# A change to a kernel

A Trainium2 kernel in raw Bass. Each change is traced through the code before it is run; then its result is given, and at the end why.

## The kernel

This version passes the check below. Parts that the changes do not touch are left out, as marked.

~~~python
from contextlib import ExitStack
import concourse.bass as bass
from concourse import mybir
F32 = mybir.dt.float32
F32R = mybir.dt.float32r
BF16 = mybir.dt.bfloat16
I32 = mybir.dt.int32
U8 = mybir.dt.uint8
ALU = mybir.AluOpType
ACT = mybir.ActivationFunctionType
AX = mybir.AxisListType.X
P = 128
NEG = -1.0e30
EPS = 1e-5
HG = 4
SLOTS = 6
Q_RUNS = ((0, 0, 3), (3, 0, 2), (5, 0, 1))
K_RUNS = ((0, 0, 3), (3, 1, 2), (5, 2, 1))
# ... lines 19 to 21 left out
def program(nc, x, ctx_t, mask_t, Wq, bq, Wk_t, bk, Wv_t, bv, Wo_t, bo, W_cross, shift_w, gate,
            xWq, xWk, xWv, xWo, gate_t, up_t, down_t, out):
    B, S, D = x.shape
    S2 = ctx_t.shape[2]
    H, HD = W_cross.shape[0], W_cross.shape[1]
    MS = shift_w.shape[1]
    HID = gate_t.shape[1]
    KT = D // P
# ... lines 30 to 32 left out
    G = B * H // HG
    GB = H // HG
    HP = P // HD
    SK = 80
# ... lines 37 to 39 left out
    VW = 2 * HD
    VC = HD + 1
    NKT = S // P
    NB = 3
    SCALE = float(HD) ** -0.5
    WSCALE = 1.0 / 127.0
    NCH = B * S // CH
    DT = S * H // P
    assert (D, HD, S, S2 <= SK, HG * VW, NCH) == (256, 16, 1024, True, P, 2 * B)
# ... lines 49 to 51 left out
    vs = dram("vs", (G, P, NKT, VC * HG), F32)
# ... lines 53 to 55 left out
    od2 = dram("od2", (G, HG, 2, HD, S), F32)
    rdn2 = dram("rdn2", (G * HG, S), F32)
# ... lines 58 to 60 left out
    with root:
# ... lines 62 to 64 left out
        def sem(name):
            return root.enter_context(nc.semaphore(name))
        def sems(name, n):
            return [sem(f"{name}{i}") for i in range(n)]
        bank = [root.enter_context(nc.psum_tensor(f"bank{i}", [P, 512], F32)) for i in range(8)]
# ... lines 70 to 89 left out
        vx = sb(root, "vx", [SK, B, H, VW])
        NSUM = J + 7
        def moments(v, s_sum, c, src, stat, mom, ve, sign=1.0):
            for j in range(J):
                nc.vector.bn_stats(stat[:, j], src[:, j]).then_inc(s_sum, 1)
# ... lines 95 to 105 left out
        def cut_products(dst, terms):
            n = 0
            for a, b in terms:
                for i, j in ((0, 0), (0, 1), (1, 0)):
                    mm = nc.tensor.matmul(dst, a[:, i], b[:, j], start=(n == 0), stop=(n == 3 * len(terms) - 1))
                    n += 1
            return mm
# ... lines 113 to 194 left out
        def qkv_sync(sp):
# ... lines 196 to 215 left out
            for dst, src in ((wo, Wo_t), (xwq, xWq), (xwo, xWo)):
                sp.dma_start(dst[:], src.rearrange("(t p) n -> p t n", p=P)).then_inc(s_later, 16)
# ... lines 218 to 245 left out
        def qkv_gpsimd(g):
# ... lines 247 to 268 left out
            nc.gpsimd.memset(vx[:], 0.0).then_inc(s_con, 1)
            g.wait_ge(s_con, 2)
            nc.gpsimd.memset(vx[0:S2, :, :, HD:VW], 1.0).then_inc(s_con, 1)
# ... lines 272 to 397 left out
        def qkv_scalar(a):
# ... lines 399 to 430 left out
            for i in range(2):
                a.wait_ge(s_cx, KT + i + 1)
                nc.scalar.activation(vx[0:S2, 2 * i:2 * i + 2, :, 0:HD],
# ... lines 434 to 462 left out
        def qkv_tensor(t):
# ... lines 464 to 471 left out
            def values(c, w):
                need(t, s_ve, 2 * (c - 1) + w + 1)
                if c == 0:
                    t.wait_ge(s_kp, 3 * KT)
                for i in range(2):
                    tok = slice((2 * w + i) * P, (2 * w + i + 1) * P)
                    m = cut_products(bank[VB[w]][:, i * D:(i + 1) * D],
                                     [(xnt[:, c % 2, :, k, tok], wv[:, :, k]) for k in range(KT)])
                m.then_inc(s_vm, 1)
# ... lines 481 to 509 left out
            for c in range(NCH):
# ... lines 511 to 522 left out
                values(c, 0)
                values(c, 1)
            t.wait_ge(s_xt, KT * NCH)
            t.wait_ge(s_r, 4 * (NCH - 1) + 1)
        def self_plan():
            mx_units, st_units, sets = [], [], []
            for half in range(2):
                for r in range(4):
                    if half:
                        mx_units += [(half, 1, r, h, 1, 0, 512, False) for h in range(HG)]
                    hb = HG // (r + 1)
                    mx_units += [(half, 2 * half, r, h, hb, half * 512, (r + 1) * P, True)
                                 for h in range(0, HG, hb)]
            for half in range(2):
                for kt in range(4 * half + 4):
                    diag = kt >= 4 * half
# ... lines 539 to 541 left out
                    first = len(st_units)
                    st_units += [(half, kt, h, hb, q0, n, diag) for h in range(0, HG, hb)]
                    sets.append((half, kt, first, len(st_units), kt == 0, kt == 4 * half + 3, q0, n, hb))
# ... lines 545 to 547 left out
        n_half = sum(1 for m in mx_units if m[0] == 0)
# ... lines 549 to 553 left out
        NMX = len(ring)
        NPS, LAG, LATE = 16, 3, 3
        MXB, STB, PVB = (0, 1, 2), (3, 4, 5), (6, 7)
        NMB, NSB = len(MXB), len(STB)
        plan, at = [], 0
        for u in range(NST):
# ... lines 560 to 565 left out
            plan += [("r", n, 1) for n in range(at, upto)]
            at = upto
# ... lines 568 to 582 left out
        NLD = 2 * len(Q_RUNS) + len(K_RUNS) + 1
# ... lines 584 to 596 left out
        def load_self(eng, g):
# ... lines 598 to 603 left out
            for slot, first, number in Q_RUNS:
                for c in range(2):
                    eng.dma_start(stq[n][HD * slot:HD * (slot + number), c],
                                  qk3[0, b, i // 2, first:first + number, :, c * 512:(c + 1) * 512]
                                  .rearrange("c (r h) s -> (c r) h s", h=HP)[:, heads]).then_inc(ld[n], 16)
            for slot, first, number in K_RUNS:
                eng.dma_start(stk[n][HD * slot:HD * (slot + number)],
                              qk3[1, b, i // 2, first:first + number]
                              .rearrange("c (r h) s -> (c r) h s", h=HP)[:, heads]).then_inc(ld[n], 16)
            eng.dma_start(va[n][:].rearrange("p n d h -> p n (d h)"), vs[g]).then_inc(ld[n], 16)
        def self_sync(sp):
            def maxima(g, c):
                sp.wait_ge(s_mxe, g * NMX + ring.index(("t", c)) + 1)
                sp.dma_start(stq[g % NB][R:RM, c].rearrange("a h q -> a (h q)"),
                             mrow[:, g % 2, c]).then_inc(md[g % 2][c], 16)
            def store(g):
                b, i = g // GB, g % GB
                sp.wait_ge(s_u, 2 * g + 2)
                for h in range(HG):
                    row = HD * (HG * (i % 2) + h)
                    sp.dma_start(oall[row:row + HD, b, i // 2],
                                 u_out[h * VW:h * VW + HD, g % 2]).then_inc(us[g % 2], 16)
                rows = S // DT * HG
                sp.dma_start(den[rows * i:rows * (i + 1), b],
                             u_out[HD:P:VW, g % 2].rearrange("a (c t) -> a c t", t=DT)).then_inc(us[g % 2], 16)
            maxima(0, 0)
            for g in range(G):
                maxima(g, 1)
                if g:
                    store(g - 1)
                    if g + NB - 1 < G:
                        sp.wait_ge(s_pv, g * NST)
                        load_self(sp, g + NB - 1)
                if g + 1 < G:
                    maxima(g + 1, 0)
# ... lines 639 to 643 left out
            store(G - 1)
# ... lines 645 to 651 left out
        def self_vector(v, first):
            def item(g, n):
                kind, m = ring[n]
                N = g * NMX + n
                src = bank[MXB[N % NMB]]
                v.wait_ge(s_mxf, N + 1)
                if kind == "t":
                    nc.vector.tensor_copy(mrow[:, g % 2, m], src[0:32, 0:P // 2].bitcast(BF16)).then_inc(s_mxe, 1)
                    return
                half, k, r, h0, hb, _, w, _ = mx_units[m]
                nc.vector.tensor_reduce(pm[:, k, h0:h0 + hb, r],
                                        src[:, 0:hb * w].rearrange("p (h w) -> p h w", h=hb),
                                        AX, ALU.max).then_inc(s_mxe, 1)
                if m == n_half - 1 or m == len(mx_units) - 1:
                    parts_of_max(g, half, N)
            def parts_of_max(g, c, N):
                v.wait_ge(s_mxe, N + 1)
# ... lines 669 to 676 left out
            if first:
# ... lines 678 to 680 left out
            for g in range(G):
                item(g, NMX - 1)
                if g + 1 < G:
# ... lines 684 to 689 left out
        def self_scalar(a):
            def outputs(g, c):
# ... lines 692 to 694 left out
                nc.scalar.activation(u_out[:, g % 2, c * 512:(c + 1) * 512], bank[PVB[c]][:],
# ... lines 696 to 698 left out
            for g in range(G):
                for u, (half, kt, h0, hb, q0, n, diag) in enumerate(st_units):
                    U = g * NST + u
# ... lines 702 to 709 left out
            outputs(G - 1, 1)
        def self_tensor(t, first):
            def maxima(g, n):
                i, N = g % NB, g * NMX + n
                kind, m = ring[n]
                dst = bank[MXB[N % NMB]]
                if n == 0:
                    t.wait_ge(ld[i], 16 * NLD * (g // NB + 1))
                need(t, s_mxe, N + 1 - NMB)
                if kind == "t":
                    t.wait_ge(s_mt, 2 * g + m + 1)
                    nc.tensor.transpose(dst[0:32, 0:P // 2].bitcast(BF16),
                                        mt[:, m].rearrange("p t m -> p (t m)"), identb[:]).then_inc(s_mxf, 1)
                    return
                half, k, r, h0, hb, k0, w, diag = mx_units[m]
                for h in range(hb):
                    mm = nc.tensor.matmul(dst[:, h * w:(h + 1) * w],
                                          stq[i][0:R, half, h0 + h, r * P:(r + 1) * P],
                                          stk[i][0:R, h0 + h, k0:k0 + w],
                                          start=(h == 0), stop=not diag, skip_group_check=True)
                if diag:
                    mm = nc.tensor.matmul(dst[:, 0:hb * w].rearrange("p (h w) -> p h w", h=hb)[:, :, w - P:w],
                                          identb[:], tri_q[:, 0:hb], start=False, stop=True, skip_group_check=True)
                mm.then_inc(s_mxf, 1)
            def scores(g, u):
                i, U = g % NB, g * NST + u
                half, kt, h0, hb, q0, n, diag = st_units[u]
                if g < NB and u == 0:
                    t.wait_ge(s_set[g], 16)
                if u == 0 or u == half_end[0]:
                    t.wait_ge(md[g % 2][half], 16 * (g // 2 + 1))
                need(t, s_ex, U + 1 - NSB)
                dst = bank[STB[U % NSB]]
                for h in range(hb):
                    mm = nc.tensor.matmul(dst[:, h * n:(h + 1) * n],
                                          stk[i][0:RM, h0 + h, kt * P:(kt + 1) * P], stq[i][0:RM, half, h0 + h, q0:q0 + n],
                                          start=(h == 0), stop=not diag, skip_group_check=True)
                if diag:
                    mm = nc.tensor.matmul(dst[:, 0:hb * n].rearrange("p (h n) -> p h n", h=hb)[:, :, 0:P],
                                          identb[:], tri_k[:, 0:hb], start=False, stop=True, skip_group_check=True)
                mm.then_inc(s_st, 1)
            def products(g, s):
                half, kt, first, end, fresh, last, q0, n, hb = sets[s]
                if fresh:
                    need(t, s_u, 2 * g + half - 1)
                t.wait_ge(s_ex, g * NST + end)
                for h in range(HG):
                    mm = nc.tensor.matmul(bank[PVB[half]][h * VW:h * VW + VC, q0:512], va[g % NB][:, kt, :, h],
                                          prob[:, (g * NST + first + h // hb) % NPS, (h % hb) * n:(h % hb + 1) * n],
                                          start=fresh, stop=last)
                mm.then_inc(s_pv, end - first)
            if first:
                for n in range(NMX - 1):
                    maxima(0, n)
# ... lines 764 to 766 left out
            for g in range(G):
                for what, which, ahead in plan:
                    if g == G - 1 and what == "s" and which in EARLY:
                        if which == min(EARLY):
                            t.wait_ge(s_mxe, G * NMX)
# ... lines 772 to 776 left out
                    elif what == "r" and g + ahead < G:
                        maxima(g + ahead, which)
            for s in range(len(sets)):
                if joint_end[s] - 1 > NST - 1 - LAG:
                    products(G - 1, s)
# ... lines 782 to 785 left out
        s_on = sem("c_on")
        s_pj = sem("c_pj")
        s_x1 = sem("c_x1_")
# ... lines 789 to 796 left out
        cs_r = sem("c_r")
# ... lines 798 to 800 left out
        OB, QB, BB, EB = (0, 1), (4, 5), (6, 7), 2
# ... lines 802 to 823 left out
        def spread(t, c, k):
# ... lines 825 to 827 left out
            need(t, s_on, n if c < N_EARLY else n - 1)
            nc.tensor.matmul(bank[EB if c < N_EARLY else BB[k]][:], sel[:, k], rd[:, b, u * CH:(u + 1) * CH],
                             start=True, stop=True).then_inc(s_bc, 1)
        def quotients(v, c, k):
# ... lines 832 to 834 left out
            nc.vector.tensor_tensor(o, bank[EB if c < N_EARLY else BB[k]][:], o, ALU.mult).then_inc(s_on, 1)
        def project2(t, c):
            t.wait_ge(s_on, KT * (c + 1))
            for w in range(2):
                need(t, s_x1, 2 * (c - 1) + w + 1)
                for i in range(2):
                    for k in range(KT):
                        mm = nc.tensor.matmul(bank[OB[w]][:, i * D:(i + 1) * D],
                                              oall[:, c // 2, k, (c % 2) * CH + (2 * w + i) * P:(c % 2) * CH + (2 * w + i + 1) * P], wo[:, k],
                                              start=(k == 0), stop=(k == KT - 1))
                mm.then_inc(s_pj, 1)
        def sums2(v, c):
            u = c % 3
            v.wait_ge(s_xb, J * (c + 1))
            for w in range(2):
                v.wait_ge(s_pj, 2 * c + w + 1)
                x_ = xres[:, c, 2 * w:2 * w + 2].rearrange("p j d -> p (j d)")
                nc.vector.tensor_tensor(x_, bank[OB[w]][:], x_, ALU.add).then_inc(s_x1, 1)
            v.wait_ge(s_x1, 2 * c + 2)
# ... lines 854 to 857 left out
            g.wait_ge(cs_sum, NSUM * (c + 1))
            need(g, cs_xn, J * (c - 2))
            nc.gpsimd.tensor_tensor(crstd[:, u], cve[:, u], mhalf[:], ALU.pow).then_inc(cs_pow, 1)
            g.wait_ge(cs_pow, c + 1)
            nc.gpsimd.tensor_tensor(cneg[:, u], cmom[:, u, 0], crstd[:, u], ALU.mult).then_inc(cs_nm, 1)
        self_early = {}
        def early(at, fn):
            self_early[at] = fn
        early(8, lambda t: spread(t, 0, 0))
        early(10, lambda t: spread(t, 0, 1))
        early(13, lambda t: project2(t, 0))
        early(15, lambda t: spread(t, 1, 0))
        early(18, lambda t: spread(t, 1, 1))
        early(22, lambda t: project2(t, 1))
        early(26, lambda t: spread(t, 2, 0))
        early(30, lambda t: spread(t, 2, 1))
        EARLY = self_early
        def mid_early_vector(v):
            for c in range(2):
                for k in range(KT):
                    quotients(v, c, k)
                sums2(v, c)
            for k in range(KT):
                quotients(v, 2, k)
        def mid_sync(sp):
            def store_queries(c, n):
                b, u = c // 2, c % 2
                sp.wait_ge(cs_lo, KT * c + n + 1)
                sp.dma_start(xq3[b, n, :, :, u * CH:(u + 1) * CH].rearrange("c p s -> p c s"),
                             cparts[:, u, n]).then_inc(cso[u], 16)
            load_keys(sp)
# ... lines 889 to 894 stand in the diff
                    load_later(sp)
                if c in (3, 4, 5):
# ... lines 897 to 902 stand in the diff
            def low(c, n):
                g.wait_ge(cs_m, KT * c + n + 1)
                nc.gpsimd.tensor_tensor(cparts[:, c % 2, n, 2], crest[:, n], cparts[:, c % 2, n, 1],
                                        ALU.subtract).then_inc(cs_lo, 1)
            power2(g, 2)
            for c in range(NCH):
                for n in range(KT):
                    low(c, n)
                if c + 3 < NCH:
                    power2(g, c + 3)
            g.wait_ge(cs_lo, KT * NCH)
        def mid_vector(v):
            def split(c, n):
                v.wait_ge(cs_hi, KT * c + n + 1)
                need(v, cs_lo, KT * (c - 1) + n + 1)
                nc.vector.scalar_tensor_tensor(crest[:, n], bank[QB[n]][:], SCALE, cparts[:, c % 2, n, 0],
                                               ALU.mult, ALU.subtract).then_inc(cs_r, 1)
            for k in range(KT):
                quotients(v, 3, k)
# ... lines 922 to 928 stand in the diff
                if c + 3 < NCH:
                    sums2(v, c + 3)
                if c == 0:
                    shares(v, B - 1)
        def mid_scalar(a):
            def normalise(c):
                a.wait_ge(cs_nm, c + 1)
                need(a, cs_tr, KT * (c - 1))
                for j in range(J):
                    nc.scalar.activation(cxn[:, c % 2, j], xres[:, c, j], ACT.Identity,
                                         scale=crstd[:, c % 3, j:j + 1],
                                         bias=cneg[:, c % 3, j:j + 1]).then_inc(cs_xn, 1)
            def turned(c):
                need(a, cs_q, KT * (c - 1))
                for k in range(KT):
                    a.wait_ge(cs_tr, KT * c + k + 1)
                    nc.scalar.activation(cxnt[:, c % 2, k], bank[TB2[k]][:], ACT.Identity).then_inc(cs_xt, 1)
            def middle(c, n):
                a.wait_ge(cs_r, KT * c + n + 1)
                nc.scalar.activation(cparts[:, c % 2, n, 1], crest[:, n], ACT.Identity).then_inc(cs_m, 1)
            normalise(0)
            normalise(1)
            turned(0)
            for c in range(NCH):
                need(a, cso[c % 2], 16 * KT * (c // 2))
                for n in range(KT):
                    a.wait_ge(cs_q, KT * c + n + 1)
                    nc.scalar.activation(cparts[:, c % 2, n, 0], bank[QB[n]][:], ACT.Identity, scale=SCALE).then_inc(cs_hi, 1)
                if c + 1 < NCH:
                    turned(c + 1)
                if c + 2 < NCH:
                    normalise(c + 2)
                for n in range(KT):
# ... lines 962 to 967 stand in the diff
                for k in range(KT):
                    need(t, cs_xt, KT * (c - 1) + k + 1)
                    for j in range(J):
                        mm = nc.tensor.transpose(bank[TB2[k]][:, j * P:(j + 1) * P],
                                                 cxn[:, c % 2, j, k * P:(k + 1) * P], ident[:])
                    mm.then_inc(cs_tr, 1)
            project2(t, 2)
            turn(0)
            t.wait_ge(s_u, 2 * G)
            for k in range(KT):
                spread(t, 3, k)
            for c in range(NCH):
                t.wait_ge(cs_xt, KT * (c + 1))
                for n in range(KT):
                    need(t, cs_r, KT * (c - 1) + n + 1)
                    for k in range(KT):
# ... lines 984 to 998 stand in the diff
        NMX2, NST2, NPS2, LAG2, AHEAD, LATE2 = len(ring2), 2 * HG, 8, 3, 2, 2
        plan2, at = [], 0
        for u in range(NST2):
            plan2.append(("s", u, 0))
            if u == LATE2:
                plan2.append(("r", NMX2 - 1, AHEAD - 1))
            plan2 += [("p", half, -1) for half in range(2) if HG * (half + 1) - 1 == NST2 + u - LAG2]
            plan2 += [("p", half, 0) for half in range(2) if HG * (half + 1) - 1 == u - LAG2]
# ... lines 1007 to 1012 stand in the diff
        s_mk = sem("d_mk")
        xs_set = sem("d_set")
        xs_mxf = sem("d_mxf")
        xs_mxe = sem("d_mxe")
        xs_cmb = sem("d_cmb")
        xs_mt = sem("d_mt")
        xmd = [sems(f"d_md{i}", 2) for i in range(2)]
        xs_st = sem("d_st")
        xs_ex = sem("d_ex")
        xs_pv = sem("d_pv")
        xs_u = sem("d_u")
        xus = sems("d_us", 2)
        s_iw = sems("d_iw", 3)
        NPC, PW = 4, KT * HID // 4
        s_ff = sem("d_ff")
        s_fl = sem("d_fl")
        def load_keys(sp):
            sp.wait_ge(s_u, 2 * G)
            for slot, first, number in K_RUNS:
                for o in range(KT):
                    sp.dma_start(xstk[HD * slot:HD * (slot + number), o * HP:(o + 1) * HP]
                                 .rearrange("p h b s -> p h (b s)"),
                                 xk3[o, first:first + number].rearrange("c (r h) s -> (c r) h s", h=HP)).then_inc(s_kx, 16)
            sp.dma_start(mku[0:S2], mask_t).then_inc(s_mu, 16)
        def load_later(sp):
            sp.wait_ge(s_pad, 2)
            sp.dma_start(mk[S2:MR].rearrange("p b s -> p (b s)").rearrange("p (n s) -> p n s", s=512),
                         ones[S2:MR, None, :].to_broadcast([MR - S2, B * S // 512, 512])).then_inc(xs_set, 16)
            sp.dma_start(xstk[R:RM].rearrange("p h b s -> p (h b s)").rearrange("p (n s) -> p n s", s=512),
                         minus[:, None, :].to_broadcast([2, H * B * SK // 512, 512])).then_inc(xs_set, 16)
        def load_weight(sp, n):
            if n == 2:
                sp.wait_ge(s_fl, NPC)
            src = (gate_t, up_t, down_t)[n]
            sp.dma_start(iw[:, n % 2].rearrange("p (t n) -> p t n", n=src.shape[1]),
                         src.rearrange("(t p) n -> p t n", p=P)).then_inc(s_iw[n], 16)
        def piece(w, j):
            return w.rearrange("p t n -> p (t n)")[:, j * PW:(j + 1) * PW]
        def ffn_weight_high(a, x):
            n, j = x // NPC, x % NPC
            a.wait_ge(s_iw[n], 16)
            i = iw[:, n % 2, j * PW:(j + 1) * PW]
            nc.scalar.activation(i.bitcast(F32), i, ACT.Identity, scale=WSCALE).then_inc(s_ff, 1)
            a.wait_ge(s_ff, 2 * x + 1)
            nc.scalar.activation(piece((wg, wu, wd)[n][:, 0], j), i.bitcast(F32), ACT.Identity).then_inc(s_ff, 1)
        def ffn_weight_low(g, x):
            n, j = x // NPC, x % NPC
            w = (wg, wu, wd)[n]
            g.wait_ge(s_ff, 2 * x + 2)
            nc.gpsimd.tensor_tensor(piece(w[:, 1], j), iw[:, n % 2, j * PW:(j + 1) * PW].bitcast(F32),
                                    piece(w[:, 0], j).bitcast(F32), ALU.subtract).then_inc(s_fl, 1)
        def masks(a):
            a.wait_ge(s_mu, 16)
            nc.scalar.activation(mk[0:S2], mku[0:S2], ACT.Identity).then_inc(s_mk, 1)
        def load_cross(sp, g):
            b, i = g // GB, g % GB
            for slot, first, number in Q_RUNS:
                for c in range(2):
                    sp.dma_start(xstq[i][HD * slot:HD * (slot + number), c],
# ... lines 1072 to 1078 stand in the diff
                             xmrow[:, g % 2, c]).then_inc(xmd[g % 2][c], 16)
# ... lines 1080 to 1089 stand in the diff
                    need(sp, xs_st, g * NST2)
                    load_cross(sp, g + GB - 1)
                if g + 1 < G:
                    maxima(g + 1, 1)
                if g:
                    store(g - 1)
                if g + AHEAD < G:
                    maxima(g + AHEAD, 0)
                if g < 2:
                    load_weight(sp, g)
                if g == 6:
                    load_weight(sp, 2)
                b = g // GB - 1
                if b >= 0 and g % GB == 1:
                    for w in range(2):
                        sp.wait_ge(xus[w], 16 * 2 * (b + 1))
                    load_den2(sp, b)
                if b >= 0 and g % GB == 2:
                    store_inverse(sp, b)
                if 7 <= g < 7 + 2 * KT:
                    load_ffn(sp, (g - 7) // KT, [(g - 7) % KT])
            store(G - 1)
        def cross_gpsimd(g):
            for x in range(3 * NPC):
                ffn_weight_low(g, x)
# ... lines 1115 to 1125 stand in the diff
                    return
                half, r = m // 4, m % 4
                nc.vector.tensor_reduce(xpm[:, half, :, r], src[:, 0:HG * SK].rearrange("p (h w) -> p h w", h=HG),
                                        AX, ALU.max).then_inc(xs_mxe, 1)
                if r == 3:
                    v.wait_ge(xs_mxe, N + 1)
                    top = xpm[:, half].rearrange("p h r -> p (h r)")
# ... lines 1133 to 1140 stand in the diff
                if g + 1 < G:
                    item(g + 1, NMX2 - 1)
                if g + AHEAD < G:
                    for n in range(NMX2 - 1):
                        item(g + AHEAD, n)
                b = g // GB - 1
                if b >= 0 and g % GB == 1:
                    inverse(v, b)
            sums3(v, 0)
            normalise3(v, 0)
        def cross_scalar(a):
            def outputs(g, c):
# ... lines 1153 to 1159 stand in the diff
                    U = g * NST2 + u
                    a.wait_ge(xs_st, U + 1)
                    need(a, xs_pv, U + 1 - NPS2)
                    nc.scalar.activation(xprob[:, U % NPS2], bank[STB[U % NSB]][0:SK, :], ACT.Exp).then_inc(xs_ex, 1)
                    if u == NST2 - 1:
                        outputs(g, 0)
                    if g and u == LAG2:
                        outputs(g - 1, 1)
# ... lines 1168 to 1178 stand in the diff
                if kind == "t":
                    t.wait_ge(xs_mt, 2 * g + m + 1)
                    nc.tensor.transpose(dst[0:32, 0:P // 2].bitcast(BF16),
                                        xmt[:, m].rearrange("p t m -> p (t m)"), identb[:]).then_inc(xs_mxf, 1)
                    return
                for h in range(HG):
                    nc.tensor.matmul(dst[:, h * SK:(h + 1) * SK], xstq[i][0:R, m // 4, h, m % 4 * P:(m % 4 + 1) * P],
                                     xstk[0:R, i * HG + h, b], start=(h == 0), stop=False, skip_group_check=True)
                nc.tensor.matmul(dst[:, 0:HG * SK], mk[:, b, m * P:(m + 1) * P], negid[:].rearrange("k h l -> k (h l)"),
                                 start=False, stop=True, skip_group_check=True).then_inc(xs_mxf, 1)
            def scores(g, u):
                i, b, U = g % GB, g // GB, g * NST2 + u
                half, h = u // HG, u % HG
                if h == 0:
                    t.wait_ge(xmd[g % 2][half], 16 * (g // 2 + 1))
                need(t, xs_ex, U + 1 - NSB)
                dst = bank[STB[U % NSB]]
                q = slice(half * 512, half * 512 + 512)
                at = (i * HG + h) * B * SK + b * SK
                cols = min(P, H * B * SK - at)
                nc.tensor.matmul(dst[0:cols, :], xstk[:].rearrange("p h b s -> p (h b s)")[0:RM, at:at + cols],
                                 xstq[i][0:RM, half, h], start=True, stop=False, skip_group_check=True)
                nc.tensor.matmul(dst[0:cols, :], negid[:].rearrange("k h l -> k (h l)")[:, 0:cols], mk[:, b, q],
                                 start=False, stop=True, skip_group_check=True).then_inc(xs_st, 1)
            def products(g, half):
                i, b = g % GB, g // GB
# ... lines 1205 to 1218 stand in the diff
                for what, which, ahead in plan2:
                    if g == G - 1 and what == "s" and which == NST2 - 3:
                        t.wait_ge(xs_mxe, G * NMX2)
                        project3(t, 0)
                    if what == "s":
                        scores(g, which)
                    elif what == "p" and g + ahead >= 0:
                        products(g + ahead, which)
                    elif what == "r" and g + ahead < G:
                        maxima(g + ahead, which)
            for half in range(2):
                if HG * (half + 1) - 1 > NST2 - 1 - LAG2:
                    products(G - 1, half)
        eld = sems("e_ld", 2)
        s_den2 = sem("e_den")
        s_rd2 = sem("e_rd")
        s_inv = sem("e_inv")
        es_on = sem("e_on")
        es_op = sem("e_op")
        es_x2 = sem("e_x2_")
        es_sum = sem("e_sum")
        es_pow = sem("e_pow")
        es_xn = sem("e_xn_")
        es_tr = sem("e_tr")
        es_xh = sem("e_xh")
        es_xt = sem("e_xt")
        es_gu = sem("e_gu")
        es_sg = sem("e_sg_")
        es_h = sem("e_h")
        es_hh = sem("e_hh")
        es_hl = sem("e_hl")
# ... lines 1250 to 1261 left out
        def load_ffn(sp, c, ks=range(KT)):
# ... lines 1263 to 1292 left out
        def project3(t, c):
            t.wait_ge(es_on, c + 1)
            for w in range(2):
                need(t, es_yo, 2 * (c - 2) + w + 1)
                for i in range(2):
                    for k in range(KT):
                        mm = nc.tensor.matmul(bank[OB[w]][:, i * D:(i + 1) * D],
                                              oin2[:, c % 2, k, (2 * w + i) * P:(2 * w + i + 1) * P], xwo[:, k],
                                              start=(k == 0), stop=(k == KT - 1))
                mm.then_inc(es_op, 1)
        def ffn_sync(sp):
            for w in range(2):
                sp.wait_ge(xus[w], 16 * (G // 2))
# ... lines 1306 to 1334 left out
        def ffn_vector(v):
# ... lines 1336 to 1352 left out
            for c in range(NCH):
# ... lines 1354 to 1368 left out
                if c == 0:
                    for w in range(2):
                        v.wait_ge(xus[w], 16 * (G // 2))
# ... lines 1372 to 1393 left out
                if more:
                    turned(c + 1)
                silu(c, HT - 1)
                if more:
                    silu(c + 1, 0)
                    silu(c + 1, 1)
        def ffn_tensor(t):
            def turn(c):
                t.wait_ge(es_xn, J * (c + 1))
                for k in range(KT):
                    need(t, es_xt, KT * (c - 1) + k + 1)
                    for j in range(J):
                        mm = nc.tensor.transpose(bank[TB2[k]][:, j * P:(j + 1) * P],
                                                 exn[:, c % 2, j, k * P:(k + 1) * P], ident[:])
                    mm.then_inc(es_tr, 1)
            def gate_up(c, h):
                if h == 0:
                    t.wait_ge(es_xt, KT * (c + 1))
                need(t, es_h, HT * c + h - 1)
                for w_, o in ((wg, 4), (wu, 5)):
                    mm = cut_products(bank[o + 2 * (h % 2)][:],
                                      [(w_[:, :, k, h * P:(h + 1) * P], exnt[:, c % 2, :, k]) for k in range(KT)])
                mm.then_inc(es_gu, 1)
            def down(c):
                t.wait_ge(es_hl, HT * (c + 1))
                if c + 1 < NCH:
                    t.wait_ge(es_x2, 2 * (c + 1) + 2)
                for w in range(2):
                    for i in range(2):
                        tok = slice((2 * w + i) * P, (2 * w + i + 1) * P)
                        mm = cut_products(bank[OB[w]][:, i * D:(i + 1) * D],
# ... lines 1425 to 1430 stand in the diff
            for c in range(NCH):
                more = c + 1 < NCH
                if more:
                    project3(t, c + 1)
                for h in range(2, HT - 1):
                    gate_up(c, h)
                if more:
                    turn(c + 1)
                gate_up(c, HT - 1)
                if more:
                    gate_up(c + 1, 0)
                    gate_up(c + 1, 1)
                down(c)
        qkv.close()
        keep = root.enter_context(ExitStack())
        oall = sb(keep, "oall", [P, B, KT, S])
        rd = sb(keep, "rd", [3 * H, B, S], BF16)
        den = sb(keep, "den", [P, B, DT])
        r3 = sb(keep, "r3", [P, 2, 3, DT], BF16)
        cstat = sb(keep, "c_stat", [P, 3, J, 6])
        cmom = sb(keep, "c_mom", [P, 3, 6, J])
        cve = sb(keep, "c_ve", [P, 3, J])
        crstd = sb(keep, "c_rstd", [P, 3, J])
        cneg = sb(keep, "c_neg", [P, 3, J])
        self_left = root.enter_context(ExitStack())
        place_self(self_left, NB - 2)
        prob = sb(self_left, "prob", [P, NPS, 512])
        u_out = sb(self_left, "u_out", [P, 2, S])
        self_left.close()
        self_right.close()
        mid_only = root.enter_context(ExitStack())
# ... lines 1462 to 1477 left out
        ffn_left = root.enter_context(ExitStack())
        oin2 = sb(ffn_left, "oin2", [P, 2, KT, CH])
        din2 = sb(ffn_left, "din2", [P, 2, KT, CH])
        den2 = sb(ffn_left, "den2", [P, B, DT])
        estat = sb(ffn_left, "e_stat", [P, 2, J, 6])
        emom = sb(ffn_left, "e_mom", [P, 2, 6, J])
        eve = sb(ffn_left, "e_ve", [P, 2, J])
        erstd = sb(ffn_left, "e_rstd", [P, 2, J])
        exn = sb(ffn_left, "e_xn", [P, 2, J, D])
        wg = sb(ffn_left, "wg", [P, 2, KT, HID], F32R)
        wu = sb(ffn_left, "wu", [P, 2, KT, HID], F32R)
        wd = sb(ffn_left, "wd", [P, 2, HT, D], F32R)
        cross_left = root.enter_context(ExitStack())
        xu = sb(cross_left, "xu", [P, 2, S])
        iw = sb(cross_left, "iw", [P, 2, KT * HID], I32)
        xprob = sb(cross_left, "xprob", [SK, NPS2, 512])
        xstq.append(sb(cross_left, f"xstq{GB - 1}", [P, 2, HG, 512], BF16))
        cross_left.close()
        cross.close()
        last = root.enter_context(ExitStack())
        yo = sb(last, "e_yo", [P, 2, J, D])
        exnt = sb(last, "e_xnt", [P, 2, 2, KT, CH], F32R)
        sg = sb(last, "e_sg", [P, 2, CH])
        hf = sb(last, "e_hf", [P, 2, CH])
        ht = sb(last, "e_ht", [P, 2, 2, HT, CH], F32R)
        with nc.Block() as block:
            @block.sync
            def _(sp):
                qkv_sync(sp)
                barrier(sp, 1)
# ... lines 1508 to 1516 stand in the diff
            def _(g):
                qkv_gpsimd(g)
                barrier(g, 1)
                self_gpsimd(g)
                mid_gpsimd(g)
                barrier(g, 2)
                cross_gpsimd(g)
                ffn_gpsimd(g)
                barrier(g, 3)
            @block.vector
            def _(v):
                qkv_vector(v)
                arrive(v)
                self_vector(v, True)
                v.wait_ge(s_phase, 5)
# ... lines 1532 to 1540 stand in the diff
            def _(a):
                qkv_scalar(a)
                barrier(a, 1)
                self_scalar(a)
                mid_scalar(a)
                barrier(a, 2)
                cross_scalar(a)
                ffn_scalar(a)
                barrier(a, 3)
            @block.tensor
            def _(t):
                qkv_tensor(t)
                arrive(t)
                self_tensor(t, True)
                t.wait_ge(s_phase, 5)
# ... lines 1556 to 1564 stand in the diff
    import numpy as np
    import concourse.bacc as bacc
    from concourse.bass_utils import run_bass_kernel_spmd
    given = {name: np.asarray(a) for name, a in inputs.items()}
    hd = given["L0_attn_W_cross"].shape[1]
    def rows_first(w):
        a = w.reshape(w.shape[:-1] + (-1, P // hd, hd))
        return np.swapaxes(a, -1, -2).reshape(w.shape)
    laid = [
        ("x", given["x"]),
        ("ctx_t", given["ctx_1024"].transpose(2, 0, 1)),
        ("mask_t", given["mask_BxSxS2_bk1"].transpose(2, 0, 1)),
        ("Wq", given["L0_attn_Wq"]),
        ("bq", given["L0_attn_bq"]),
        ("Wk_t", rows_first(given["L0_attn_Wk"].T)),
        ("bk", rows_first(given["L0_attn_bk"])),
        ("Wv_t", given["L0_attn_Wv"].T),
        ("bv", given["L0_attn_bv"]),
        ("Wo_t", given["L0_attn_Wo"].T),
        ("bo", given["L0_attn_bo"]),
        ("W_cross", given["L0_attn_W_cross"]),
        ("shift_w", given["L0_attn_shift_weights"]),
        ("gate", given["L0_attn_gate"]),
        ("xWq", rows_first(given["L0_xattn_Wq"])),
        ("xWk", rows_first(given["L0_xattn_Wk"])),
        ("xWv", given["L0_xattn_Wv"]),
        ("xWo", given["L0_xattn_Wo"]),
        ("gate_t", given["L0_ffn_w_gate"].T),
        ("up_t", given["L0_ffn_w_up"].T),
        ("down_t", given["L0_ffn_w_down"].T),
    ]
# ... lines 1596 to 1605 left out
~~~

## The check

Each version is built for the chip and then run in the instruction-level simulator with its race detector on. The run must end, and the outputs must be finite and agree with the reference within bounds. A version can fail by a data race, a semaphore race, a deadlock, NaN or inf, wrong values, a read of memory that it has not written, or a refusal by the build. The simulator fills memory that was never written with NaN and refuses most reads of bytes that still belong to an earlier tile. The race detector takes semaphore waits and drains, with what follows from them, as order. Queue order serves between TensorE's matmuls and transposes, except in the row-tile case below; on another engine it does not order a compute instruction's write after an earlier compute instruction's read, whatever the distance. It also counts as data races, when nothing orders them, two engines on one PSUM bank and 32-partition quadrant, reads included; two matmuls from different row tiles of one tiling mode into one bank and quadrant; and two Pool instructions in which different Q7 cores both read or both write the same 16 partitions, the cores being counted from each operand's start partition. A wait on an engine's compute instruction covers its earlier compute instructions. Most reads of SBUF or PSUM bytes last written under another tensor's name are refused, padding included.

## Change 1, to the kernel above

~~~diff
--- before.py
+++ after.py
@@ -889,6 +889,8 @@
             for c in range(NCH):
                 for n in range(KT):
                     store_queries(c, n)
+                if c == NCH - 2:
+                    cross_sync(sp, 0)
                 if c == 0:
                     store_shares(sp, B - 1)
                     load_shares(sp, B - 1)
@@ -897,6 +899,8 @@
                     for w in range(2):
                         sp.wait_ge(cso[w], 16 * KT)
                     load_cross(sp, c - 3)
+            cross_sync(sp, 1)
+            cross_sync(sp, 2)
             for w in range(2):
                 sp.wait_ge(cso[w], 16 * KT * B)
         def mid_gpsimd(g):
@@ -922,7 +926,9 @@
             sums2(v, 2)
             for c in range(NCH):
                 for n in range(KT):
+                    lead_vector(v, c, n)
                     split(c, n)
+                lead_vector(v, c, KT)
                 if c + 4 < NCH:
                     for k in range(KT):
                         quotients(v, c + 4, k)
@@ -962,6 +968,12 @@
                     middle(c, n)
                 if c == 2:
                     masks(a)
+        def lead_vector(v, c, n):
+            if (c, n) in LEAD_AT:
+                cross_vector(v, lead_range(c, n))
+        def lead_tensor(t, c, n):
+            if (c, n) in LEAD_AT:
+                cross_tensor(t, lead_range(c, n))
         def mid_tensor(t):
             def turn(c):
                 t.wait_ge(cs_xn, J * (c + 1))
@@ -984,15 +996,16 @@
                         mm = nc.tensor.matmul(bank[QB[n]][:], xwq[:, k, n * P:(n + 1) * P], cxnt[:, c % 2, k],
                                               start=(k == 0), stop=(k == KT - 1))
                     mm.then_inc(cs_q, 1)
+                    lead_tensor(t, c, n)
                 if c + 4 < NCH:
                     for k in range(KT):
                         spread(t, c + 4, k)
                 if c + 1 < NCH:
                     turn(c + 1)
+                lead_tensor(t, c, KT)
                 if c + 3 < NCH:
                     project2(t, c + 3)
             t.wait_ge(cs_xt, KT * NCH)
-            t.wait_ge(cs_r, KT * NCH)
         ring2 = [("m", i) for i in range(8)]
         ring2.insert(6, ("t", 0))
         ring2.append(("t", 1))
@@ -1007,6 +1020,12 @@
             upto = max(0, u + 1 - LATE2) * (NMX2 - 1) // (NST2 - LATE2)
             plan2 += [("r", n, AHEAD) for n in range(at, upto)]
             at = upto
+        XMXB, XPVB = (0, 1, 6), (2, 7)
+        LEAD_AT = {(NCH - 3, KT): 3, (NCH - 2, 0): 2, (NCH - 2, 1): 2, (NCH - 2, KT): 3, (NCH - 1, 0): 3}
+        def lead_range(c, n):
+            at = sum(LEAD_AT[k] for k in sorted(LEAD_AT) if k < (c, n))
+            return range(at, at + LEAD_AT.get((c, n), 0))
+        N_LEAD = sum(LEAD_AT.values())
         xld = sems("d_ld", GB)
         s_kx = sem("d_kx")
         s_mu = sem("d_mu")
@@ -1072,7 +1091,7 @@
                                  xq3[b, i // 2, first:first + number, :, c * 512:(c + 1) * 512]
                                  .rearrange("c (r h) s -> (c r) h s", h=HP)
                                  [:, HG * (i % 2):HG * (i % 2 + 1)]).then_inc(xld[i], 16)
-        def cross_sync(sp, first):
+        def cross_sync(sp, step):
             def maxima(g, c):
                 sp.wait_ge(xs_mxe, g * NMX2 + ring2.index(("t", c)) + 1)
                 sp.dma_start(xstq[g % GB][R:RM, c].rearrange("a h q -> a (h q)"),
@@ -1080,10 +1099,8 @@
             def store(g):
                 sp.wait_ge(xs_u, 2 * g + 2)
                 sp.dma_start(od2[g:g + 1].rearrange("a h w r t -> (a h w r) t"), xu[:, g % 2]).then_inc(xus[g % 2], 16)
-            if first:
-                maxima(0, 0)
-                maxima(0, 1)
-                maxima(1, 0)
+            if step < 3:
+                maxima(step // 2, step % 2)
                 return
             for g in range(G):
                 if g + GB - 1 < G:
@@ -1115,11 +1132,11 @@
             for c in range(2):
                 quotients3(g, c)
             power3(g, 0)
-        def cross_vector(v, first):
+        def cross_vector(v, some):
             def item(g, n):
                 kind, m = ring2[n]
                 N = g * NMX2 + n
-                src = bank[MXB[N % NMB]]
+                src = bank[XMXB[N % NMB]]
                 v.wait_ge(xs_mxf, N + 1)
                 if kind == "t":
                     nc.vector.tensor_copy(xmrow[:, g % 2, m], src[0:32, 0:P // 2].bitcast(BF16)).then_inc(xs_mxe, 1)
@@ -1133,8 +1150,8 @@
                     nc.vector.tensor_copy(xmt[:, half, 0], top).then_inc(xs_cmb, 1)
                     v.wait_ge(xs_cmb, 2 * g + half + 1)
                     nc.vector.tensor_tensor(xmt[:, half, 1], top, xmt[:, half, 0], ALU.subtract).then_inc(xs_mt, 1)
-            if first:
-                for n in range(AHEAD * NMX2 - 1):
+            if some:
+                for n in some:
                     item(n // NMX2, n % NMX2)
                 return
             for g in range(G):
@@ -1153,7 +1170,7 @@
                 if c == 0:
                     need(a, xus[g % 2], 16 * (g // 2))
                 a.wait_ge(xs_pv, g * NST2 + HG * (c + 1))
-                nc.scalar.activation(xu[:, g % 2, c * 512:(c + 1) * 512], bank[PVB[c]][:],
+                nc.scalar.activation(xu[:, g % 2, c * 512:(c + 1) * 512], bank[XPVB[c]][:],
                                      ACT.Identity).then_inc(xs_u, 1)
             for g in range(G):
                 for u in range(NST2):
@@ -1168,11 +1185,11 @@
                     if u == NST2 - 2 and 1 <= g <= 3 * NPC:
                         ffn_weight_high(a, g - 1)
             outputs(G - 1, 1)
-        def cross_tensor(t, first):
+        def cross_tensor(t, some):
             def maxima(g, n):
                 i, b, N = g % GB, g // GB, g * NMX2 + n
                 kind, m = ring2[n]
-                dst = bank[MXB[N % NMB]]
+                dst = bank[XMXB[N % NMB]]
                 if n == 0:
                     t.wait_ge(xld[i], 32 * len(Q_RUNS) * (b + 1))
                 need(t, xs_mxe, N + 1 - NMB)
@@ -1205,14 +1222,17 @@
                 need(t, xs_u, 2 * g + half - 1)
                 t.wait_ge(xs_ex, g * NST2 + HG * (half + 1))
                 for h in range(HG):
-                    mm = nc.tensor.matmul(bank[PVB[half]][h * VW:(h + 1) * VW, :], vx[:, b, i * HG + h],
+                    mm = nc.tensor.matmul(bank[XPVB[half]][h * VW:(h + 1) * VW, :], vx[:, b, i * HG + h],
                                           xprob[:, (g * NST2 + half * HG + h) % NPS2], start=True, stop=True)
                 mm.then_inc(xs_pv, HG)
-            if first:
-                t.wait_ge(s_kx, 16 * KT * len(K_RUNS))
-                t.wait_ge(s_mk, 1)
-                t.wait_ge(xs_set, 32)
-                for n in range(AHEAD * NMX2 - 1):
+            if some:
+                if some[0] == 0:
+                    t.wait_ge(s_kx, 16 * KT * len(K_RUNS))
+                    t.wait_ge(s_mk, 1)
+                    t.wait_ge(xs_set, 32)
+                    t.wait_ge(s_x1, 2 * NCH)
+                    t.wait_ge(s_on, KT * NCH)
+                for n in some:
                     maxima(n // NMX2, n % NMX2)
                 return
             for g in range(G):
@@ -1425,6 +1445,7 @@
                                           [(ht[:, c % 2, :, h, tok], wd[:, :, h]) for h in range(HT)])
                     mm.then_inc(es_y, 1)
             t.wait_ge(s_fl, 3 * NPC)
+            t.wait_ge(xs_u, 2 * G - 1)
             turn(0)
             gate_up(0, 0)
             gate_up(0, 1)
@@ -1508,9 +1529,8 @@
                 self_sync(sp)
                 mid_sync(sp)
                 arrive(sp)
-                cross_sync(sp, True)
                 sp.wait_ge(s_phase, 10)
-                cross_sync(sp, False)
+                cross_sync(sp, 3)
                 ffn_sync(sp)
                 barrier(sp, 3)
             @block.gpsimd
@@ -1532,9 +1552,9 @@
                 self_vector(v, False)
                 mid_vector(v)
                 arrive(v)
-                cross_vector(v, True)
+                cross_vector(v, range(N_LEAD, AHEAD * NMX2 - 1))
                 v.wait_ge(s_phase, 10)
-                cross_vector(v, False)
+                cross_vector(v, None)
                 ffn_vector(v)
                 barrier(v, 3)
             @block.scalar
@@ -1556,9 +1576,9 @@
                 self_tensor(t, False)
                 mid_tensor(t)
                 arrive(t)
-                cross_tensor(t, True)
+                cross_tensor(t, range(N_LEAD, AHEAD * NMX2 - 1))
                 t.wait_ge(s_phase, 10)
-                cross_tensor(t, False)
+                cross_tensor(t, None)
                 ffn_tensor(t)
                 barrier(t, 3)
 def kernel(**inputs):
~~~

### Trace

Step 1. The hunks, in order.
- `mid_sync`: `cross_sync(sp, 0)` at c == NCH-2, and steps 1 and 2 after the chunk loop.
- `mid_vector`: `lead_vector` before each split and after the pair of splits.
- `lead_vector`/`lead_tensor`: new helpers.
- `mid_tensor`: lead calls after each query matmul and after `turn`; `t.wait_ge(cs_r, KT * NCH)` removed.
- Tables: `XMXB=(0,1,6)`, `XPVB=(2,7)`, `LEAD_AT`, `lead_range`, `N_LEAD`.
- `cross_sync`: `first` becomes `step`.
- `cross_vector`, `cross_tensor`: banks move to XMXB; `some` is a range.
- Scalar `outputs` and tensor `products`: bank becomes XPVB.
- Lead entry in `cross_tensor`: new waits on s_x1 and s_on.
- `ffn_tensor`: new wait on xs_u.
- Block bodies: calls take new arguments, and `cross_sync(sp, True)` after `arrive(sp)` is removed.

Step 2. Index coverage. KT=2. The value of B is not printed. `load_cross` at c in (3,4,5) and twelve weight pieces spread over g suit B=4, so NCH=8, G=16, GB=4. ring2 is m0..m5, t0, m6, m7, t1, so NMX2=10 and t0 is index 6, t1 index 9. `lead_range` gives (5,2): 0-2; (6,0): 3,4; (6,1): 5,6; (6,2): 7-9; (7,0): 10-12. N_LEAD=13, and the tail is range(13,19). Together 0..18, which equals the old `range(AHEAD * NMX2 - 1)`. No range is empty, so `if some` is true each time, and None takes the main loop. `some[0] == 0` holds only at (5,2). LEAD_AT is bound before the Block bodies call the helpers.

Step 3. Are banks 0, 1 and 6 free at (5,2)? Banks 0 and 1 are OB. The last `project2(t, 7)` is issued at c=4 and read by `sums2(v, 7)`. Bank 6 is BB[0]; its last spread, chunk 7, is issued at c=3 and read by `quotients(v, 7, 0)`. Increments on s_x1 total 2 per chunk, 16, and on s_on KT per chunk, 16. `t.wait_ge(s_x1, 2 * NCH)` and `t.wait_ge(s_on, KT * NCH)` require the final counts, so every vector read is complete. Bank 6 in its PVB role ended under `t.wait_ge(s_u, 2 * G)`. The query matmuls running beside the leads use QB (4,5). TB2's line is left out, but `ffn_tensor` uses it beside 0,1 and 4-7, which points to (2,3).

Step 4. Rotation inside XMXB. Item N uses XMXB[N % 3]. Item 3 reuses bank 0 after `need(t, s_mxe...)` in its cross form, `need(t, xs_mxe, N + 1 - NMB)` = 1, meaning item 0 was reduced. Item 12 needs 10 (item 9). The vector waits `xs_mxf` at N+1. Writer and reader of each bank alternate.

Step 5. Can the four queues deadlock?
- Tensor at (5,2): `turn(6)` needs normalise(6) and turned(5), issued by scalar at c=4. s_mk comes from masks at c=2; s_kx from the start of `mid_sync`; xs_set from `load_later` at c=0; xld[0] from the c=3 load. `sums2(v, 7)` stands in vector's c=4 trip. All precede.
- Vector at (5,2) takes items 0-2 after split(5,1).
- (6,0): tensor issues Q(6,0), needing cs_r 11, then items 3,4 needing xs_mxe 1 and 2. Vector takes them, then split(6,0). Item 3 is r==3, so it raises xs_mt to 1.
- (6,1): Q(6,1) needs cs_r 12, from split(5,1). Item 6 is t0 and needs xs_mt 1.
- (6,2): item 9 is t1 and needs xs_mt 2, raised by item 8, which vector handles in the same call before item 9.
- (7,0): item 10 needs xld[1], from the c=4 load.

No tensor wait names a split that stands behind the vector item awaiting it.

Step 6. Sync queue. Step 0 waits xs_mxe 7, reached at (6,1). The DMAs before it are issued, and chunk 7's `need(a, cso[1], 96)` uses stores of chunks 1, 3 and 5, so scalar does not depend on what sync blocks. Step 1 gives maxima(0,1), xs_mxe 10, reached at (6,2). Step 2 gives maxima(1,0), xs_mxe 17, reached in the tail range(13,19). That tail runs after `arrive(v)`/`arrive(t)` and before `wait_ge(s_phase, 10)`; sync now arrives later, but the tail does not await the phase. No cycle, provided `arrive` only signals; its body is left out, and the old order relied on the separate wait line in the same way.

Step 7. Buffer reuse by earlier vector writes. Item 10 rewrites xpm half 0; the earlier reads end with the subtraction raising xs_mt 1. Tensor's t0 waits for that, raises xs_mxf 7, and vector's item 6 waits for 7. Half 1 follows through t1 and xs_mxf 10 before item 14. xmt half 0 is rewritten by item 13, after t0's read, by the same wait. xmrow is indexed g % 2, so the two early groups are disjoint. The row-maxima DMA writes xstq rows R:RM, while `maxima` reads 0:R: disjoint partitions.

Step 8. Do xpm, xmt or xmrow share bytes with mid buffers? Their allocations are left out. The printed `cross_left` holds only xu, iw, xprob and the last xstq, all still first written after phase 10. The old code already wrote the three before that phase while gpsimd could still be in mid. Nothing printed shows an overlap.

Step 9. Other lead inputs. mk and xstk have s_mk, s_kx and xs_set on the tensor queue. negid is not written in the printed `mid_gpsimd`, whose body is wholly visible; its writer is left out, in an earlier part.

Step 10. What did the removed cs_r wait protect? Scores write STB (3,4,5), and 4,5 are read by split. Scores follow s_phase 10. Gpsimd arrives only after `g.wait_ge(cs_lo, KT * NCH)`, whose chain is split, cs_r, middle, cs_m, low. So all splits have finished. Scalar's own QB reads precede cs_m likewise. Bank 3's and bank 2's turned reads are under the kept `cs_xt` wait.

Step 11. XPVB. Bank 2 for half 0: `need(t, xs_u, 2 * g - 1)` means outputs(g-1,0) is done; outputs run (0,0),(0,1),(1,0), as the u==3 and u==7 branches show. Bank 7 for half 1 needs 2g, outputs(g-1,1). Cross maxima no longer touch bank 2, so the two roles do not meet. M per head stays VW=32 rows at the same column tiles.

Step 12. Exit to the feed-forward part. `project3(t, 0)` takes banks 0,1 after xs_mxe reaches G*NMX2. `turn(0)` takes bank 2, last read by outputs(G-1,0), which is increment number 2G-1: precisely the new `t.wait_ge(xs_u, 2 * G - 1)`. Bank 3's exps are covered by the last products' xs_ex wait. gate_up(0,1) on bank 6 is now safer, its readers being the maxima. Bank 7 is still read by outputs(G-1,1), as before; the ordering passes through es_xt, whose producers are partly left out, and the change does not move that read or that write.

Step 13. Semaphore counts. xmd[0][0], xmd[0][1] and xmd[1][0] each get one DMA early, as before; the next increment, maxima(2,0), needs items issued after scores(0,0) has passed its wait. No new shared count arises.

Step 14. Weighing. No fault is found on printed lines. The riskiest new access is the lead maxima writing banks 0, 1 and 6 during mid, closed by the final-count waits on s_x1 and s_on; next is bank 2 at `turn(0)`, closed by xs_u 2G-1. Unseen allocations remain the residual risk. The forecast is a pass.

Verdict before the run: it passes the check (chance of passing: 86 in 100).

### Result

The version passed the check. It also gave the right result on a Trainium2 chip.

## Why change 1 passed

A near version failed with a data race:

~~~text
PsumBankConflict: PSUM bank conflict (core 0): PE WRITE(bank0) and the earlier DVE READ(bank0) both use PSUM bank 0, partitions 0-31, and nothing orders them: the earlier instruction is DVE instruction #1061 and engine PE is only synchronized with DVE instructions through #1060.
Prior Instruction I-3364 : DVE TensorTensor wait:S[c_pj]>=15 out=[dt.float32@xres_set+7168:[[8192, 128], [1, 512]]] in=[dt.float32@bank0_set:[[512, 128], [1, 512]], dt.float32@xres_set+7168:[[8192, 128], [1, 512]]] op=AluOpType.add  update:S[c_x1_]++1
[cut]
~~~

From that version to this one:

~~~diff
--- before.py
+++ after.py
@@ -1231,4 +1231,6 @@
                     t.wait_ge(s_mk, 1)
                     t.wait_ge(xs_set, 32)
+                    t.wait_ge(s_x1, 2 * NCH)
+                    t.wait_ge(s_on, KT * NCH)
                 for n in some:
                     maxima(n // NMX2, n % NMX2)
@@ -1444,4 +1446,5 @@
                     mm.then_inc(es_y, 1)
             t.wait_ge(s_fl, 3 * NPC)
+            t.wait_ge(xs_u, 2 * G - 1)
             turn(0)
             gate_up(0, 0)
~~~

The place most easily broken is bank 0. `XMXB = (0, 1, 6)` puts cross maxima, run early inside `mid_tensor`, into banks that `sums2` and `quotients` read in that phase. With B = 4 (the message's 8192-element `xres` row is 8 chunks of 1024), `project2(t, 7)` is issued at c = 4 and the first lead comes at c = 5, after `turn(6)`.

Without the added waits, the tensor queue's `cs_r` waits reach only 10 by then, which is `split(4, 1)`. The vector engine issues `sums2(v, 7)` after that split. The message fits: its reader has `wait:S[c_pj]>=15` and `xres_set+7168`, so it is chunk 7, w = 0. The PE knows #1060 and not #1061. The PE instruction is not named; item 0 of the lead is likely.

`t.wait_ge(s_x1, 2 * NCH)` asks for 16, the final count, so both reads of chunk 7 are complete. Before the change, the cross maxima came after the whole chunk loop. Its query matmuls wait for `cs_r` up to 14, which is `split(6, 1)` and stands after `sums2(v, 7)`, so the order was there even before the removed `t.wait_ge(cs_r, KT * NCH)`.

The deciding rule: two engines on one PSUM bank and quadrant need a semaphore order, reads included. The PSUM page of the Trainium skill states it as a hardware error, and the message reports it. The near version on the chip: not run.

The trace in hindsight. The forecast was right. Step 3 decided it, by setting the final counts of 16 on `s_x1` and `s_on` against the last readers of banks 0, 1 and 6. Step 10 asked what the removed `cs_r` wait protected and listed the split reads; `sums2(v, 7)` did not depend on that wait, and step 3 had covered that read for the early leads. Step 2 inferred B = 4, which the message's 8192 and 7168 bear out. Steps 3, 6, 8, 9 and 12 rested partly on left-out lines: TB2, `arrive`, the allocations, the writer of `negid`, the `es_xt` producers. The pass shows no fault from them in the simulator.

To carry over. When work is moved earlier onto PSUM banks that another phase still uses, find each bank's last reader and check that a wait on the writing queue covers it, above all where the move passes a wait that covered it before.
